# Delay the simple RNN by one more step, give its block input product its own slot, and shift the expert windows to match

A Trainium2 kernel in raw Bass, reviewed for correctness before it was run.

## The reference

~~~python
import numpy as np
import jax
import jax.numpy as jnp
def _softmax(x, axis=-1):
    return jax.nn.softmax(x, axis=axis)
def _gelu(x):
    return jax.nn.gelu(x, approximate=True)
def _silu(x):
    return jax.nn.silu(x)
def _sigmoid(x):
    return jax.nn.sigmoid(x)
def _layernorm(x, axis=-1, eps=1e-05):
    m = jnp.mean(x, axis=axis, keepdims=True)
    v = jnp.var(x, axis=axis, keepdims=True)
    return (x - m) / jnp.sqrt(v + eps)
def _scatter_add(tgt, idx, src, axis=0):
    return tgt.at[idx].add(src)
def _segment_sum(src, seg, n):
    return jax.ops.segment_sum(src, seg, n)
kernel_name = 'mk_cond_resid_d4_seqx_r4_8253bb'
def setup_inputs(seed: int=0):
    np.random.seed(seed)
    _w = jnp.asarray
    def _rec_inputs():
        import jax
        import jax.numpy as jnp
        _rk = jax.random.key(seed)
        x = -0.000125 + 0.9999 * jax.random.normal(jax.random.fold_in(_rk, 1), (8, 256, 256), jnp.float32)
        _lenS = 256 - jax.random.randint(jax.random.fold_in(_rk, 7), (8,), 0, max(1, 256 // 4) + 1, jnp.int32)
        _lenS2 = 256 - jax.random.randint(jax.random.fold_in(_rk, 8), (8,), 0, max(1, 256 // 4) + 1, jnp.int32)
        cond_1024 = -0.00493535 + 1.00056 * jax.random.normal(jax.random.fold_in(_rk, 11), (8, 256), jnp.float32)
        return (x, cond_1024)
    x, cond_1024 = _rec_inputs()
    def _L0_cond_setup():
        import jax, jax.numpy as jnp
        import numpy as np
        import math
        D = 256
        H = 256
        key = jax.random.key(seed)
        k1, k2, k3, k4 = jax.random.split(key, 4)
        x = jax.random.normal(k1, (64, 128, D), dtype=jnp.float32)
        h0 = jax.random.normal(k2, (64, H), dtype=jnp.float32)
        Wx = jax.random.normal(k3, (D, 4 * H), dtype=jnp.float32) / math.sqrt(D)
        Wh = jax.random.normal(k4, (H, 4 * H), dtype=jnp.float32) / math.sqrt(H)
        b = jnp.zeros((4 * H,), dtype=jnp.float32)
        return {'x': x, 'h0': h0, 'Wx': Wx, 'Wh': Wh, 'b': b}
    _L0_cond_all = _L0_cond_setup()
    _L0_cond_in = {k: v for k, v in _L0_cond_all.items() if k in ('Wx', 'Wh', 'b')}
    del _L0_cond_all
    def _L1_cond_setup():
        import jax, jax.numpy as jnp
        import numpy as np
        N, T, D, H = (128, 128, 256, 256)
        key = jax.random.key(seed)
        k1, k2, k3, k4 = jax.random.split(key, 4)
        x = jax.random.normal(k1, (N, T, D), dtype=jnp.float32)
        h0 = jax.random.normal(k2, (N, H), dtype=jnp.float32)
        Wx = jax.random.normal(k3, (D, H), dtype=jnp.float32) / np.sqrt(D)
        Wh = jax.random.normal(k4, (H, H), dtype=jnp.float32) / np.sqrt(H)
        b = jnp.zeros((H,), dtype=jnp.float32)
        return {'x': x, 'h0': h0, 'Wx': Wx, 'Wh': Wh, 'b': b}
    _L1_cond_all = _L1_cond_setup()
    _L1_cond_in = {k: v for k, v in _L1_cond_all.items() if k in ('Wx', 'Wh', 'b')}
    del _L1_cond_all
    def _L2_cond_setup():
        import jax, jax.numpy as jnp
        import numpy as np
        NUM_EXPERTS = 4
        TOP_K = 2
        key = jax.random.key(seed)
        ks = jax.random.split(key, 16)
        B, L, D, E, H = (8, 192, 256, NUM_EXPERTS, 1024)
        s = 0.02
        return {'context_c': jax.random.normal(ks[0], (B, L, D), jnp.float32), 'time_cond': jax.random.normal(ks[1], (B, D), jnp.float32), 'gate_w': jax.random.normal(ks[2], (3 * D, E), jnp.float32) * s, 'gate_b': jnp.zeros((E,), jnp.float32), 'time_w': jax.random.normal(ks[3], (D, 2 * E), jnp.float32) * s, 'time_b': jnp.zeros((2 * E,), jnp.float32), 'ew1': jax.random.normal(ks[4], (E, D, H), jnp.float32) * s, 'eb1': jnp.zeros((E, H), jnp.float32), 'ew2': jax.random.normal(ks[5], (E, H, D), jnp.float32) * s, 'eb2': jnp.zeros((E, D), jnp.float32), 'sw1': jax.random.normal(ks[6], (D, H), jnp.float32) * s, 'sb1': jnp.zeros((H,), jnp.float32), 'sw2': jax.random.normal(ks[7], (H, D), jnp.float32) * s, 'sb2': jnp.zeros((D,), jnp.float32)}
    _L2_cond_all = _L2_cond_setup()
    _L2_cond_in = {k: v for k, v in _L2_cond_all.items() if k in ('gate_w', 'gate_b', 'time_w', 'time_b', 'ew1', 'eb1', 'ew2', 'eb2', 'sw1', 'sb1', 'sw2', 'sb2')}
    del _L2_cond_all
    def _L3_cond_setup():
        import jax, jax.numpy as jnp
        import numpy as np
        import math
        N, T, D, H = (64, 128, 256, 256)
        key = jax.random.key(seed)
        k1, k2, k3, k4 = jax.random.split(key, 4)
        x = jax.random.normal(k1, (N, T, D), dtype=jnp.float32)
        h0 = jax.random.normal(k2, (N, H), dtype=jnp.float32)
        Wx = jax.random.normal(k3, (D, 4 * H), dtype=jnp.float32) / math.sqrt(D)
        Wh = jax.random.normal(k4, (H, 4 * H), dtype=jnp.float32) / math.sqrt(H)
        b = jnp.zeros((4 * H,), dtype=jnp.float32)
        return {'x': x, 'h0': h0, 'Wx': Wx, 'Wh': Wh, 'b': b}
    _L3_cond_all = _L3_cond_setup()
    _L3_cond_in = {k: v for k, v in _L3_cond_all.items() if k in ('Wx', 'Wh', 'b')}
    del _L3_cond_all
    return {'x': x, 'cond_1024': cond_1024, 'L0_cond_Wx': _L0_cond_in['Wx'], 'L0_cond_Wh': _L0_cond_in['Wh'], 'L0_cond_b': _L0_cond_in['b'], 'L1_cond_Wx': _L1_cond_in['Wx'], 'L1_cond_Wh': _L1_cond_in['Wh'], 'L1_cond_b': _L1_cond_in['b'], 'L2_cond_gate_w': _L2_cond_in['gate_w'], 'L2_cond_gate_b': _L2_cond_in['gate_b'], 'L2_cond_time_w': _L2_cond_in['time_w'], 'L2_cond_time_b': _L2_cond_in['time_b'], 'L2_cond_ew1': _L2_cond_in['ew1'], 'L2_cond_eb1': _L2_cond_in['eb1'], 'L2_cond_ew2': _L2_cond_in['ew2'], 'L2_cond_eb2': _L2_cond_in['eb2'], 'L2_cond_sw1': _L2_cond_in['sw1'], 'L2_cond_sb1': _L2_cond_in['sb1'], 'L2_cond_sw2': _L2_cond_in['sw2'], 'L2_cond_sb2': _L2_cond_in['sb2'], 'L3_cond_Wx': _L3_cond_in['Wx'], 'L3_cond_Wh': _L3_cond_in['Wh'], 'L3_cond_b': _L3_cond_in['b']}
def reference(x, cond_1024, L0_cond_Wx, L0_cond_Wh, L0_cond_b, L1_cond_Wx, L1_cond_Wh, L1_cond_b, L2_cond_gate_w, L2_cond_gate_b, L2_cond_time_w, L2_cond_time_b, L2_cond_ew1, L2_cond_eb1, L2_cond_ew2, L2_cond_eb2, L2_cond_sw1, L2_cond_sb1, L2_cond_sw2, L2_cond_sb2, L3_cond_Wx, L3_cond_Wh, L3_cond_b):
    import jax
    import jax.numpy as jnp
    def _L0_cond_ref(x, h0, Wx, Wh, b):
        import jax, jax.numpy as jnp
        import numpy as np
        import math
        D = 256
        H = 256
        xz = jnp.einsum('ntd,dk->ntk', x, Wx) + b
        c0 = jnp.zeros_like(h0)
        def step(carry, xz_t):
            prev_h, prev_c = carry
            z = xz_t + prev_h @ Wh
            ai, af, ao, ag = jnp.split(z, 4, axis=1)
            i = jax.nn.sigmoid(ai)
            f = jax.nn.sigmoid(af)
            o = jax.nn.sigmoid(ao)
            g = jnp.tanh(ag)
            next_c = f * prev_c + i * g
            next_h = o * jnp.tanh(next_c)
            return ((next_h, next_c), next_h)
        _, hs = jax.lax.scan(step, (h0, c0), jnp.swapaxes(xz, 0, 1))
        return jnp.swapaxes(hs, 0, 1)
    def _L1_cond_ref(x, h0, Wx, Wh, b):
        import jax, jax.numpy as jnp
        import numpy as np
        N, T, D, H = (128, 128, 256, 256)
        xp = jnp.einsum('ntd,dh->nth', x, Wx) + b
        def step(prev_h, xp_t):
            next_h = jnp.tanh(xp_t + prev_h @ Wh)
            return (next_h, next_h)
        _, h = jax.lax.scan(step, h0, jnp.swapaxes(xp, 0, 1))
        return jnp.swapaxes(h, 0, 1)
    def _L2_cond_ref(context_c, time_cond, gate_w, gate_b, time_w, time_b, ew1, eb1, ew2, eb2, sw1, sb1, sw2, sb2):
        import jax, jax.numpy as jnp
        import numpy as np
        NUM_EXPERTS = 4
        TOP_K = 2
        B, L, D = context_c.shape
        E, K = (NUM_EXPERTS, TOP_K)
        L_head = L_wrist = L // 3
        head = context_c[:, :L_head]
        wrist = context_c[:, L_head:L_head + L_wrist]
        proprio = context_c[:, L_head + L_wrist:]
        full_agg = context_c.mean(axis=1)
        hp_agg = jnp.concatenate([head, proprio], axis=1).mean(axis=1)
        wp_agg = jnp.concatenate([wrist, proprio], axis=1).mean(axis=1)
        gate_in = jnp.concatenate([full_agg, hp_agg, wp_agg], axis=-1)
        gate_logits = gate_in @ gate_w + gate_b
        mod = jax.nn.silu(time_cond) @ time_w + time_b
        scale, shift = jnp.split(mod, 2, axis=-1)
        gate_logits = gate_logits * (1.0 + scale) + shift
        gate_scores = jax.nn.softmax(gate_logits, axis=-1)
        topk_w, topk_i = jax.lax.top_k(gate_scores, K)
        topk_w = topk_w / (topk_w.sum(axis=-1, keepdims=True) + 1e-08)
        onehot = (topk_i[..., None] == jnp.arange(E)[None, None, :]).astype(context_c.dtype)
        w_be = jnp.sum(topk_w[..., None] * onehot, axis=1)
        mask = np.ones((E, L), dtype=np.float32)
        mask[1, L_head:L_head + L_wrist] = 0.0
        mask[2, :L_head] = 0.0
        mask = jnp.asarray(mask)
        out = jnp.zeros_like(context_c)
        for e in range(E):
            h = jax.nn.gelu(context_c @ ew1[e] + eb1[e], approximate=True)
            y = h @ ew2[e] + eb2[e]
            out = out + w_be[:, e][:, None, None] * mask[e][None, :, None] * y
        shared = jax.nn.gelu(context_c @ sw1 + sb1, approximate=True) @ sw2 + sb2
        return out + shared
    def _L3_cond_ref(x, h0, Wx, Wh, b):
        import jax, jax.numpy as jnp
        import numpy as np
        import math
        N, T, D, H = (64, 128, 256, 256)
        Hdim = h0.shape[1]
        c0 = jnp.zeros_like(h0)
        xW = jnp.einsum('ntd,dk->tnk', x, Wx) + b
        def step(carry, xw_t):
            prev_h, prev_c = carry
            a = xw_t + prev_h @ Wh
            i = jax.nn.sigmoid(a[:, :Hdim])
            f = jax.nn.sigmoid(a[:, Hdim:2 * Hdim])
            o = jax.nn.sigmoid(a[:, 2 * Hdim:3 * Hdim])
            g = jnp.tanh(a[:, 3 * Hdim:])
            next_c = f * prev_c + i * g
            next_h = o * jnp.tanh(next_c)
            return ((next_h, next_c), next_h)
        _, hs = jax.lax.scan(step, (h0, c0), xW)
        return jnp.transpose(hs, (1, 0, 2))
    x = x + _L0_cond_ref(x, cond_1024, L0_cond_Wx, L0_cond_Wh, L0_cond_b)
    x = x + _L1_cond_ref(x, cond_1024, L1_cond_Wx, L1_cond_Wh, L1_cond_b)
    x = x + _L2_cond_ref(x, cond_1024, L2_cond_gate_w, L2_cond_gate_b, L2_cond_time_w, L2_cond_time_b, L2_cond_ew1, L2_cond_eb1, L2_cond_ew2, L2_cond_eb2, L2_cond_sw1, L2_cond_sb1, L2_cond_sw2, L2_cond_sb2)
    x = x + _L3_cond_ref(x, cond_1024, L3_cond_Wx, L3_cond_Wh, L3_cond_b)
    return x
_drawn_inputs = setup_inputs
def setup_inputs(seed=0):
    import zlib
    import numpy as np
    out = dict(_drawn_inputs(seed))
    spreads = {'L0_cond_b': (0.0, 0.1),
     'L1_cond_b': (0.0, 0.1),
     'L2_cond_gate_b': (0.0, 0.1),
     'L2_cond_time_b': (0.0, 0.1),
     'L2_cond_eb1': (0.0, 0.403),
     'L2_cond_eb2': (0.0, 0.1),
     'L2_cond_sb1': (0.0, 0.267),
     'L2_cond_sb2': (0.0, 0.1),
     'L3_cond_b': (0.0, 0.287)}
    factors = {'L2_cond_gate_w': 2.907}
    for name, (base, spread) in spreads.items():
        noise = np.random.default_rng([zlib.crc32(name.encode()), seed]).standard_normal(out[name].shape)
        drawn = base * np.exp(spread * noise) if base else spread * noise
        out[name] = jnp.asarray(drawn.astype(out[name].dtype))
    for name, factor in factors.items():
        out[name] = (out[name] * factor).astype(out[name].dtype)
    return out
~~~

## The kernel before

This version passed the check below.

Parts that the change does not touch are left out, as marked.

~~~python
from contextlib import ExitStack
import concourse.bass as bass
from concourse import mybir
F32 = mybir.dt.float32
F16 = mybir.dt.float16
I32 = mybir.dt.int32
ALU = mybir.AluOpType
ACT = mybir.ActivationFunctionType
AX_X = mybir.AxisListType.X
P = 128
HALVES = 2
GATES = 4
PARTS = 2
GATE_COLUMN = (3, 1, 0, 2)
CANDIDATE = 3
BLOCK = 32
PASS = 2 * BLOCK
GROUP = 2
SPREAD = 44
PRODUCTS_SLOT = 8
TANH_SCALE = 0.7978845608028654
CUBIC = 0.044715
H_SCALE = 256.0
W_TOP = 2.0 ** 14
def cond_residual_kernel(nc, x, cond_1024, L0_Wx, L0_Wh, L0_b, L1_Wx, L1_Wh, L1_b, gate_w, gate_b, time_w, time_b,
                         ew1, eb1, ew2, eb2, sw1, sb1, sw2, sb2, L3_Wx, L3_Wh, L3_b, out):
    B, T, D = x.shape
    E, _, H = ew1.shape
    assert D == HALVES * P and B == 8 and T % PASS == 0 and L0_Wh.shape == (D, GATES * D)
    PASSES = T // PASS
    BLOCKS = T // BLOCK
    TOK = BLOCK * B
    COLS = HALVES * B
    NE = E + 1
    TILES = H // P
    GPE = TILES // GROUP
    GROUPS = NE * GPE
    THIRD = T // 3
    SPANS = ((0, THIRD), (THIRD, 2 * THIRD), (2 * THIRD, T))
    FILLS = HALVES * GATES // 2
    BANK = 2 * TOK
    assert BANK == 512 and GROUP * TOK == BANK and HALVES * TOK == BANK
    XTILES = TOK // P
    LAG = 3
# ... lines 45 to 50 left out
    MM_PER_ITEM = GROUP * HALVES
    MMS = len(items) * MM_PER_ITEM
    class Window:
        def __init__(self, width):
            self.width = width
            begin = {it: n * MM_PER_ITEM * width // MMS for n, it in enumerate(items)}
            end = {it: (((n + 1) * MM_PER_ITEM - 1) * width) // MMS for n, it in enumerate(items)}
            self.up = [end["up", q] for q in range(GROUPS)]
            self.square = self.up
            self.tanh = self.hid = [step + 2 for step in self.up]
            assert all(self.hid[q] < begin["down", q] for q in range(GROUPS))
            assert all(self.hid[q] <= self.up[q + 2] for q in range(GROUPS - 2))
            self.out = [end["down", GPE * (e + 1) - 1] for e in range(NE)]
        def matmuls(self, w):
            return [n for n in range(MMS) if n * self.width // MMS == w]
    SLOW, FAST, MIDDLE = Window(PASS), Window(BLOCK), Window(SPREAD)
    ROWS = {}
    at = 0
    for name, rows_ in (("eb1", E * TILES), ("sb1", TILES), ("eb2", E * HALVES), ("sb2", HALVES),
                        ("L0_b", GATES * HALVES), ("L1_b", HALVES), ("L3_b", GATES * HALVES), ("cond", B * HALVES)):
        ROWS[name] = at
        at += rows_
    NROWS = at
    with ExitStack() as ctx:
        def sb(name, shape, dt=F32):
            return ctx.enter_context(nc.sbuf_tensor(name, shape, dt))
        def psum(name):
            return ctx.enter_context(nc.psum_tensor(name, [P, 512], F32))
        def sem(name):
            return ctx.enter_context(nc.semaphore(name))
        wx = sb("wx", [P, HALVES, GATES * D])
        wh = sb("wh", [P, HALVES, GATES * D])
        wh16 = sb("wh16", [P, PARTS, HALVES, GATES * D], F16)
        wx1 = sb("wx1", [P, HALVES, D])
        wh1 = sb("wh1", [P, HALVES, D])
        wh1_16 = sb("wh1_16", [P, PARTS, HALVES, D], F16)
# ... lines 87 to 148 left out
        y_dram = nc.dram_tensor("expert_out", [BLOCKS, 1 + NE, P, BANK], F32, kind="Internal").ap()
# ... lines 150 to 158 left out
        z_ready, zs_ready, gates_ready, prod_ready, cell_ready, o_ready, cell_tanh, h_parts, h_ready = (
            sem(n) for n in ("z_ready", "zs_ready", "gates_ready", "prod_ready", "cell_ready", "o_ready",
                             "cell_tanh", "h_parts", "h_ready"))
        rnn_x_ready, rnn_xz_ps, rnn_xz_ready = sem("rnn_x_ready"), sem("rnn_xz_ps"), sem("rnn_xz_ready")
        rnn_z_ready, rnn_zt_ready, rnn_zs_ready, rnn_tanh, rnn_h1_ready, rnn_h_ready = (
            sem(n) for n in ("rnn_z_ready", "rnn_zt_ready", "rnn_zs_ready", "rnn_tanh", "rnn_h1_ready", "rnn_h_ready"))
# ... lines 165 to 174 left out
        block = ctx.enter_context(nc.Block())
        def column(name, n=0):
            return vec[:, ROWS[name] + n:ROWS[name] + n + 1]
        def columns(name, n, start=0):
            return vec[:, ROWS[name] + start:ROWS[name] + start + n]
        def cond_T():
            return columns("cond", COLS).rearrange("p (b h) -> p h b", h=HALVES)
        LAID = 8
        Z_COLS = GATES * PARTS * B
        assert LAID * Z_COLS == 512 and BLOCK % LAID == 0
        def z_of(slot, m):
            first = slot % LAID * Z_COLS
            return z_banks[m][:, first:first + Z_COLS].rearrange("p (g a b) -> p g a b", a=PARTS, b=B)
        def lstm_at(i):
            return not (isinstance(i, int) and i == PASSES)
        def rnn_at(i, s):
            if isinstance(i, int) and not 0 <= PASS * i + s - BLOCK < T:
                return None
            t = s - BLOCK
            return t % BLOCK, (t // BLOCK) % 2, i * PASS + t, 2 * i + t // BLOCK
        def experts_a(i, s):
            if isinstance(i, int) and i == 0:
                return None
            if isinstance(i, int) and i == PASSES:
                return FAST, s, PASSES - 1
            return SLOW, s, i - 1
        FIRST_H3 = 20
        def experts_b(s):
            c = PASSES + s // SPREAD
            return (MIDDLE, s % SPREAD, c) if c < BLOCKS else None
        LOAD_SLOT = 24
        assert all(SPREAD * (c - PASSES + 1) < BLOCK * (c - 2) + LOAD_SLOT for c in range(PASSES, BLOCKS))
        def combine(ops, on, n, parity, k):
            flat = "p t h b -> p (t h) b"
            acc = x2[:, parity].rearrange(flat)
            back = y_back[k - 1].rearrange(flat)
            if k == 1:
                on.wait_ge(y_loaded, 16 * NE * (n + 1))
                if n > 1:
                    on.wait_ge(x3_ready, n - 1)
            if n > 0 or k > 1:
                on.wait_ge(x2_sum, E * n + k - 1)
            ops.tensor_tensor(part[:].rearrange(flat), back, wb[:, k - 1, None, :].to_broadcast([P, 2 * BLOCK, B]),
                              ALU.mult).then_inc(x2_part, 1)
            on.wait_ge(x2_part, E * n + k)
            base = y_back[E].rearrange(flat) if k == 1 else acc
            ops.tensor_tensor(acc, base, part[:].rearrange(flat), ALU.add).then_inc(x2_sum, 1)
        @block.sync
        def _(sp):
            def at(v):
                return v if isinstance(v, int) else sp.snap(v)
            def load_x(n):
                t, taken = at(n % BLOCKS * BLOCK), at(n)
                if not isinstance(n, int) or n > 0:
                    sp.wait_ge(xT_ps, taken)
                for j in range(XTILES):
# ... lines 231 to 250 left out
            sp.dma_start(wh1[:], L1_Wh.rearrange("(k p) n -> p k n", p=P)).then_inc(w1_in, 16)
            sp.dma_start(wx1[:], L1_Wx.rearrange("(k p) n -> p k n", p=P)).then_inc(w1_in, 16)
            for e in range(NE):
                w1 = ew1[e] if e < E else sw1
                w2 = ew2[e] if e < E else sw2
                sp.dma_start(up_w[:, e], w1.rearrange("(k p) n -> p k n", p=P)).then_inc(expert_dma[e], 16)
                sp.dma_start(down_w[:, e], w2.rearrange("(j p) n -> p j n", p=P)).then_inc(expert_dma[e], 16)
# ... lines 258 to 264 left out
            def store_experts(win, w, c):
                for e in range(NE):
                    if w == win.out[e]:
                        c_at = at(c)
                        if e == E:
                            written, count = y_shared, at(c + 1)
                        elif e in (1, 2):
                            written, count = y_masked, at(2 * c + e)
                        else:
                            written, count = y_evac, at(2 * (NE * c + e + 1))
                        sp.wait_ge(written, count)
                        dst = y_dram[bass.ds(c_at, 1), 1 + e].rearrange("a p n -> (a p) n")
                        sp.dma_start(dst, y[:, e].rearrange("p t h b -> p (t h b)")).then_inc(expert_dma[e], 16)
            def body_a(i):
                for s in range(PASS if lstm_at(i) else BLOCK):
                    if lstm_at(i) and s % BLOCK == 0:
                        load_x(2 * i + s // BLOCK + 1)
                    if experts_a(i, s) is not None:
                        store_experts(*experts_a(i, s))
            body_a(0)
            with sp.Fori(1, PASSES) as i:
                body_a(i)
            sp.wait_ge(xz_ps, FILLS * (BLOCKS + 1))
            sp.dma_start(wx[:], L3_Wx.rearrange("(k p) n -> p k n", p=P)).then_inc(wx_in, 16)
            body_a(PASSES)
            def load_block(n):
                if n > 0:
# ... lines 292 to 319 left out
        def _(pe):
            def mm(out_ap, lhsT, rhs, start, stop):
                return nc.tensor.matmul(out_ap, lhsT, rhs, start=start, stop=stop, skip_group_check=True)
            def tb(ap):
                return ap.rearrange("p (t b) -> p t b", b=B)
            def gate_column(gate, m):
# ... lines 326 to 333 left out
            def x_product(fill, r, rhs):
                j, k = r // HALVES, r % HALVES
                m, gate = fill // 2, 2 * (fill % 2) + j
                c = gate_column(gate, m)
                last = mm(tb(bulk[fill % 2][:, j * TOK:(j + 1) * TOK]), wx[:, k, c:c + P], rhs[:, :, k, :],
                          k == 0, k == HALVES - 1)
                if r == 2 * HALVES - 1:
                    last.then_inc(xz_ps, 1)
            def lay_xz(parity, slot, lstm, steps):
                if not (isinstance(steps, int) and steps == 0):
                    pe.wait_ge(zs_ready, HALVES * steps)
                for m in range(HALVES):
                    out_z = z_banks[m][:].rearrange("p (n a b) -> p n a b", a=PARTS, b=B)[:, :, 0]
                    mm(out_z, ident_z[:, lstm], xz[:, parity, m, slot:slot + LAID].rearrange("p t g b -> p (t g) b"),
                       True, False)
            def lstm_step(step, starts, slot):
                for k in range(HALVES):
                    pe.wait_ge(h_ready, HALVES * (step + starts - 1) + k + 1)
                    for m in range(HALVES):
                        zp = z_of(slot, m).rearrange("p g a b -> p g (a b)")
                        for gate in range(GATES):
                            c = gate_column(gate, m)
                            for a in range(PARTS):
                                last = mm(zp[:, gate], wh16[:, a, k, c:c + P], h16[:, k].rearrange("p a b -> p (a b)"),
                                          False, k == a == 1)
                        if k == 1:
                            last.then_inc(z_ready, 1)
            def first_h(bank, n):
                c = gate_column(n % GATES, n // GATES)
                for k in range(HALVES):
                    last = mm(bank[:, n * B:(n + 1) * B], wh[:, k, c:c + P], cond_T()[:, k], k == 0, k == 1)
                if n == GATES * HALVES - 1:
                    last.then_inc(h0_z, 1)
            def rnn_step(slot, parity, done, c):
                if slot == 0:
                    pe.wait_ge(rnn_x_ready, c + 1)
                    for m in range(HALVES):
                        for k in range(HALVES):
                            last = mm(tb(bulk[1][:, m * TOK:(m + 1) * TOK]), wx1[:, k, m * P:(m + 1) * P],
                                      rnn_x[:, parity, :, k, :], k == 0, k == 1)
                    last.then_inc(rnn_xz_ps, 1)
                pe.wait_ge(rnn_h_ready, done + 1)
                for k in range(HALVES):
                    for m in range(HALVES):
                        for a in range(PARTS):
                            last = mm(z1[:, m * PARTS * B:(m + 1) * PARTS * B], wh1_16[:, a, k, m * P:(m + 1) * P],
                                      rnn_h16[:, k].rearrange("p a b -> p (a b)"), k == m == a == 0, k == a == 1)
                last.then_inc(rnn_z_ready, 1)
            def expert_products(win, w, c):
                for n in win.matmuls(w):
                    kind, q = items[n // MM_PER_ITEM]
                    r = n % MM_PER_ITEM
                    e, g = q // GPE, q % GPE
                    if kind == "up":
                        if r == 0 and q == 0:
                            pe.wait_ge(x1_ready, c + 1)
                        if r == 0 and q >= 2:
                            pe.wait_ge(u_ready, GROUPS * c + q - 1)
                        j, k = r // HALVES, r % HALVES
                        last = mm(tb(up_ps[q % 2][:, j * TOK:(j + 1) * TOK]),
                                  up_w[:, e, k, (GROUP * g + j) * P:(GROUP * g + j + 1) * P],
                                  x1[:, bass.ds(c * BLOCK, BLOCK), k, :], k == 0, k == 1)
                        if r == MM_PER_ITEM - 1:
                            last.then_inc(up_done, 1)
                    else:
                        if r == 0:
                            pe.wait_ge(hid_ready, GROUPS * c + q + 1)
                            if g == 0 and e > 0:
                                pe.wait_ge(y_evac, 2 * (NE * c + e))
                        m, j = r // GROUP, r % GROUP
# ... lines 404 to 425 left out
            for m in range(HALVES):
                for k in range(HALVES):
                    last = mm(z1[:, m * B:(m + 1) * B], wh1[:, k, m * P:(m + 1) * P], cond_T()[:, k], k == 0, k == 1)
            last.then_inc(rnn_z_ready, 1)
            pe.wait_ge(first_rnn_ready, 1)
            pe.wait_ge(wh1_split, 1)
            pe.wait_ge(wh_split, 1)
            pe.wait_ge(h0_added, 1)
            lay_xz(0, 0, 0, 0)
            def next_products(n, slot, rhs, with_rnn):
                fill, r = divmod(slot - PRODUCTS_SLOT, 5)
                if 0 <= fill < FILLS and r < 4:
                    if r == 0:
                        if fill == 1 and with_rnn is not None:
                            pe.wait_ge(rnn_xz_ready, with_rnn + 1)
                        if fill >= 2:
                            pe.wait_ge(xz_ready, FILLS * n + fill - 1)
                    x_product(fill, r, rhs)
            def body_a(i):
                for s in range(PASS if lstm_at(i) else BLOCK):
                    slot, parity = s % BLOCK, s // BLOCK
                    if lstm_at(i):
                        lstm_step(PASS * i + s, 1, slot)
                    if isinstance(i, int) and i == 0 and 0 <= s - FIRST_H3 < GATES * HALVES:
                        if s == FIRST_H3:
                            pe.wait_ge(wh_in, 32)
                        first_h(up_ps[0], s - FIRST_H3)
                    if slot == 0:
                        pe.wait_ge(xz_ready, FILLS * (2 * i + parity + 1))
                    r = rnn_at(i, s)
                    if r is not None:
                        rnn_step(*r)
                    if lstm_at(i):
                        n = 2 * i + parity + 1
                        if slot == 2:
                            transposes(n)
                        if slot == PRODUCTS_SLOT:
                            pe.wait_ge(xT_ready, n + 1)
                        next_products(n, slot, xT[:, 1 - parity], None if r is None else r[3])
                    if experts_a(i, s) is not None:
                        expert_products(*experts_a(i, s))
                    if lstm_at(i):
                        if slot == BLOCK - 1:
                            pe.wait_ge(xz_ready, FILLS * (n + 1))
                            lay_xz(1 - parity, 0, 0, PASS * i + s + 1)
                        elif slot % LAID == LAID - 1:
                            lay_xz(parity, slot + 1, 0, PASS * i + s + 1)
            body_a(0)
            for e in range(NE):
                pe.wait_ge(expert_dma[e], 32)
            pe.wait_ge(h0_added, 2)
            with pe.Fori(1, PASSES) as i:
                body_a(i)
            body_a(PASSES)
            pe.wait_ge(gate_params_in, 64)
            pe.wait_ge(rnn_xz_ready, BLOCKS)
            pe.wait_ge(g_dve, 1)
            for n in range(3 * HALVES):
                mm(bulk[0][0:B, 0:E], gate_in[:, n // HALVES, n % HALVES, :], gate_w_sb[:, n, :], n == 0, False)
            mm(bulk[0][0:B, 0:E], ones[0:1, 0:B], gate_b_sb[0:1, :], False, True)
            for n in range(HALVES):
                mm(bulk[1][0:B, 0:2 * E], silu[:, n * B:(n + 1) * B], time_w_sb[:, n, :], n == 0, False)
            mm(bulk[1][0:B, 0:2 * E], ones[0:1, 0:B], time_b_sb[0:1, :], False, True).then_inc(g_pe, 1)
            pe.wait_ge(g_dve, 2)
            mm(bulk[0][:, 0:E * B], ones[0:B, :], spread[:].rearrange("p e b -> p (e b)"), True, True).then_inc(g_pe, 1)
            XB = BLOCKS + 1
            pe.wait_ge(wx_in, 32)
# ... lines 493 to 533 left out
        def _(act):
# ... lines 535 to 549 left out
            def expert_steps(win, w, c):
# ... lines 551 to 555 left out
                for e in range(NE):
                    if w == win.out[e]:
                        act.wait_ge(down_done, NE * c + e + 1)
                        act.wait_ge(expert_dma[e], 32 + 16 * c)
                        for m in range(HALVES):
                            bias = column("eb2", HALVES * e + m) if e < E else column("sb2", m)
                            nc.scalar.activation(y[:, e, :, m, :],
                                                 down_ps[:, m * TOK:(m + 1) * TOK].rearrange("p (t b) -> p t b", b=B),
                                                 ACT.Identity, bias=bias, scale=0.5).then_inc(y_evac, 1)
                for q in range(GROUPS):
                    if w == win.up[q]:
# ... lines 567 to 570 left out
                        for j in range(GROUP):
                            bias = column("eb1", e * TILES + g * GROUP + j) if e < E else column("sb1", g * GROUP + j)
                            last = nc.scalar.activation(u[:, q % 4, j * TOK:(j + 1) * TOK],
                                                        up_ps[q % 2][:, j * TOK:(j + 1) * TOK], ACT.Identity, bias=bias)
                        last.then_inc(u_ready, 1)
                        act.wait_ge(u_ready, GROUPS * c + q + 1)
                        if q >= 2:
                            act.wait_ge(hid_ready, GROUPS * c + q - 1)
                        nc.scalar.activation(inner[:, q % 2], u[:, q % 4], ACT.Square,
                                             scale=CUBIC ** 0.5).then_inc(sq_ready, 1)
            act.wait_ge(vec_ready, 1)
            nc.scalar.activation(silu[:], columns("cond", COLS), ACT.Sigmoid).then_inc(g_act, 1)
            def body_a(i):
                for s in range(PASS if lstm_at(i) else BLOCK):
                    if lstm_at(i):
                        lstm_gates(PASS * i + s, 0)
                    r = rnn_at(i, s)
                    if r is not None:
                        rnn_step(*r)
                    if lstm_at(i):
                        lstm_cell(PASS * i + s)
                    if experts_a(i, s) is not None:
                        expert_steps(*experts_a(i, s))
            body_a(0)
            with act.Fori(1, PASSES) as i:
                body_a(i)
            body_a(PASSES)
            act.wait_ge(g_shifted, 1)
            nc.scalar.activation(gs[:, 12:16], gs[:, 8:12], ACT.Exp).then_inc(g_act, 1)
            for s in range(T):
                lstm_gates(T + s, 2)
                lstm_cell(T + s)
                if experts_b(s) is not None:
                    expert_steps(*experts_b(s))
        @block.vector
        def _(dve):
# ... lines 607 to 650 left out
            def add_first_h(product):
# ... lines 652 to 654 left out
                nc.vector.scalar_tensor_tensor(
                    first[:, :, 1:GATES].rearrange("p h g b -> p h (g b)"),
                    product[:, :, 1:GATES].rearrange("p h g b -> p h (g b)"), 0.5,
                    first[:, :, 1:GATES].rearrange("p h g b -> p h (g b)"), ALU.mult, ALU.add).then_inc(h0_added, 1)
            def z_sum(step, slot, m):
                dve.wait_ge(z_ready, HALVES * step + m + 1)
# ... lines 661 to 665 left out
            def new_cell(step, m):
                dve.wait_ge(prod_ready, HALVES * step + m + 1)
                nc.vector.scalar_tensor_tensor(cell[:, m, 0], prod[:, m, 0], 0.5, prod[:, m, 1], ALU.mult,
                                               ALU.add).then_inc(cell_ready, 1)
            def output_gate(m):
                nc.vector.tensor_scalar(o_scaled[:, m], cell[:, m, GATES], 1.0, H_SCALE / 2, ALU.add,
# ... lines 672 to 680 left out
            def lstm_step(step, slot, rnn):
                z_sum(step, slot, 0)
                z_sum(step, slot, 1)
                if rnn is not None:
                    rnn_z(*rnn)
                gate_products(step, 0)
                if rnn is not None:
                    rnn_sum(*rnn)
                new_cell(step, 0)
                gate_products(step, 1)
                output_gate(0)
                new_cell(step, 1)
                output_gate(1)
                h_high(step, slot, 0)
                if rnn is not None:
                    rnn_high(*rnn)
                h_low(step, slot, 0)
                h_high(step, slot, 1)
                if rnn is not None:
                    rnn_low(*rnn)
                h_low(step, slot, 1)
            def rnn_z(slot, parity, done, c):
                if slot == 0:
                    dve.wait_ge(rnn_xz_ps, c + 1)
                    for m in range(HALVES):
                        last = nc.vector.tensor_scalar(
                            rnn_xz[:, :, m, :], bulk[1][:, m * TOK:(m + 1) * TOK].rearrange("p (t b) -> p t b", b=B),
                            column("L1_b", m), None, ALU.add)
                    last.then_inc(rnn_xz_ready, 1)
                    dve.wait_ge(rnn_xz_ready, c + 1)
                    if isinstance(c, int) and c == 0:
                        then(nc.vector.tensor_tensor(rnn_xz[:, 0].rearrange("p h b -> p (h b)"),
                                                     rnn_xz[:, 0].rearrange("p h b -> p (h b)"), first_rnn[:],
                                                     ALU.add))
                zp = z1[:, 0:COLS * PARTS].rearrange("p (n a b) -> p n a b", a=PARTS, b=B)
                dve.wait_ge(rnn_z_ready, done + 2)
                nc.vector.scalar_tensor_tensor(rnn_zt[:], zp[:, :, 1], unscale[:, 1:2], rnn_xz[:, slot], ALU.mult,
                                               ALU.add).then_inc(rnn_zt_ready, 1)
            def rnn_sum(slot, parity, done, c):
                zp = z1[:, 0:COLS * PARTS].rearrange("p (n a b) -> p n a b", a=PARTS, b=B)
                dve.wait_ge(rnn_zt_ready, done + 1)
                nc.vector.scalar_tensor_tensor(rnn_zs[:], zp[:, :, 0], unscale[:, 1:2], rnn_zt[:], ALU.mult,
                                               ALU.add).then_inc(rnn_zs_ready, 1)
            def rnn_high(slot, parity, done, c):
                dve.wait_ge(rnn_tanh, done + 1)
                nc.vector.tensor_scalar(rnn_h16[:, :, 0], rnn_h[:, parity, slot], H_SCALE, None,
# ... lines 727 to 731 left out
            def take_xT(n, parity):
                dve.wait_ge(xT_ps, n + 1)
                for k in range(HALVES):
                    last = nc.vector.tensor_copy(
                        xT[:, parity, :, k, :].rearrange("p t b -> p b t"),
                        bulk[0][:, k * TOK:(k + 1) * TOK].rearrange("p (b t) -> p b t", t=BLOCK))
                last.then_inc(xT_ready, 1)
            def take_xz(n, fill, parity, bias, gates=(0, 1)):
# ... lines 740 to 755 left out
            def expert_steps(win, w, c):
                for q in range(GROUPS):
                    if w == win.hid[q]:
                        dve.wait_ge(th_done, GROUPS * c + q + 1)
                        nc.vector.scalar_tensor_tensor(hid[:, q % 4], inner[:, q % 2], 1.0, u[:, q % 4],
                                                       ALU.add, ALU.mult).then_inc(hid_ready, 1)
            dve.wait_ge(wh_in, 16)
            find_max(0, wh)
# ... lines 764 to 777 left out
            dve.wait_ge(rnn_z_ready, 1)
            nc.vector.tensor_copy(first_rnn[:], z1[:, 0:COLS]).then_inc(first_rnn_ready, 1)
            nc.vector.memset(rnn_h16[:], 0.0).then_inc(rnn_h_ready, 1)
            def sum_span(n):
                a, b_ = SPANS[n]
                return nc.vector.reduce_sum(sums[:, n].rearrange("p h b -> p (h b)"),
                                            x1[:, a:b_].rearrange("p t h b -> p (h b) t"), AX_X)
            def in_drain(s):
                if s == 1:
                    find_scale(2)
                elif s == 4:
                    split_high(2, wh, wh16).then_inc(high_ready, 1)
                elif s == 7:
                    dve.wait_ge(high_ready, 1)
                    split_low(2, wh, wh16, wh_split)
                elif s in (10, 13):
                    assert SPANS[1][1] <= T - BLOCK
                    dve.wait_ge(x1_ready, BLOCKS - 1)
                    sum_span((s - 10) // 3)
            def body_a(i):
                for s in range(PASS if lstm_at(i) else BLOCK):
                    slot, parity = s % BLOCK, s // BLOCK
                    step = PASS * i + s
                    r = rnn_at(i, s)
                    if lstm_at(i):
                        lstm_step(step, slot, r)
                    elif r is not None:
                        for part_ in (rnn_z, rnn_sum, rnn_high, rnn_low):
                            part_(*r)
                    if lstm_at(i):
                        n = 2 * i + parity + 1
                        if isinstance(i, int) and i == 0 and s == FIRST_H3 + GATES * HALVES:
                            dve.wait_ge(h0_z, 2)
                            nc.vector.tensor_copy(first_h3[:], up_ps[0][:, 0:GATES * COLS]).then_inc(h0_added, 1)
                            dve.wait_ge(wh_in, 32)
                            find_max(2, wh)
                        if slot == 3:
                            take_xT(n, 1 - parity)
                        next_products(n, slot, 1 - parity, "L0_b")
                        if slot == BLOCK - 1:
                            dve.wait_ge(h_parts, PARTS * HALVES * (step + 1))
                            flat = "p t h b -> p (t h b)"
                            nc.vector.scalar_tensor_tensor(rnn_x[:, parity].rearrange(flat), h_seq[:].rearrange(flat),
                                                           1 / H_SCALE, xT[:, parity].rearrange(flat), ALU.mult,
                                                           ALU.add).then_inc(rnn_x_ready, 1)
                    if experts_a(i, s) is not None:
                        expert_steps(*experts_a(i, s))
                    if not lstm_at(i):
                        in_drain(s)
            body_a(0)
            with dve.Fori(1, PASSES) as i:
                body_a(i)
            body_a(PASSES)
            dve.wait_ge(x1_ready, BLOCKS)
            then(sum_span(2))
            head, wrist, proprio = (sums[:, n] for n in range(3))
            lengths = [b_ - a for a, b_ in SPANS]
            then(nc.vector.tensor_tensor(gate_in[:, 1], head, proprio, ALU.add))
            then(nc.vector.tensor_tensor(gate_in[:, 2], wrist, proprio, ALU.add))
            then(nc.vector.tensor_tensor(gate_in[:, 0], gate_in[:, 1], wrist, ALU.add))
            then(nc.vector.tensor_scalar(gate_in[:, 0], gate_in[:, 0], 1.0 / T, None, ALU.mult))
            then(nc.vector.tensor_scalar(gate_in[:, 1], gate_in[:, 1], 1.0 / (lengths[0] + lengths[2]), None, ALU.mult))
# ... lines 840 to 847 left out
            one = gs[:, 40:41]
            then(nc.vector.tensor_copy(mod, bulk[1][0:B, 0:2 * E]))
            then(nc.vector.tensor_scalar(mod[:, 0:E], mod[:, 0:E], 1.0, None, ALU.add))
            then(nc.vector.tensor_tensor(logits, bulk[0][0:B, 0:E], mod[:, 0:E], ALU.mult))
            then(nc.vector.tensor_tensor(logits, logits, mod[:, E:2 * E], ALU.add))
            then(nc.vector.reduce_max(one, logits, AX_X))
            nc.vector.tensor_scalar(shifted, logits, one, None, ALU.subtract).then_inc(g_shifted, 1)
# ... lines 855 to 874 left out
            dve.wait_ge(g_pe, 2)
            nc.vector.tensor_copy(wb[:].rearrange("p e b -> p (e b)"), bulk[0][:, 0:E * B]).then_inc(wb_ready, 1)
            dve.wait_ge(wb_ready, 1)
            for k in range(1, NE):
                combine(nc.vector, dve, 0, 0, k)
            XB = BLOCKS + 1
# ... lines 881 to 886 left out
            def take_out(n):
                dve.wait_ge(out_ps, n + 1)
                if n > 0:
                    dve.wait_ge(stored, 16 * XTILES * n)
                nc.vector.tensor_copy(out_rows[:].rearrange("p j d -> p (j d)"), bulk[0][:]).then_inc(out_ready, 1)
            for s in range(T):
                n, slot = divmod(s, BLOCK)
# ... lines 894 to 910 left out
        def _(pool):
# ... lines 912 to 927 left out
            def expert_steps(win, w, c):
                for q in range(GROUPS):
                    if w == win.square[q]:
# ... lines 931 to 934 left out
                        pool.wait_ge(pool_chain, n + 1)
                        nc.gpsimd.tensor_tensor(v, v, u[:, q % 4], ALU.add).then_inc(poly_done, 1)
                for e in (1, 2, E):
                    if w == win.out[e]:
                        pool.wait_ge(y_evac, 2 * (NE * c + e + 1))
                        if e < E:
                            mask = keep[:, e - 1, bass.ds(c * BLOCK, BLOCK)]
                            nc.gpsimd.tensor_tensor(
                                y[:, e].rearrange("p t h b -> p t (h b)"), y[:, e].rearrange("p t h b -> p t (h b)"),
                                mask[:, :, None].to_broadcast([P, BLOCK, COLS]), ALU.mult).then_inc(y_masked, 1)
                        else:
                            nc.gpsimd.tensor_tensor(
                                y[:, e].rearrange("p t h b -> p (t h b)"), y[:, e].rearrange("p t h b -> p (t h b)"),
                                x1[:, bass.ds(c * BLOCK, BLOCK)].rearrange("p t h b -> p (t h b)"),
                                ALU.add).then_inc(y_shared, 1)
            def body_a(i):
                for s in range(PASS if lstm_at(i) else BLOCK):
                    r = rnn_at(i, s)
                    if r is not None and r[0] == BLOCK - 1:
                        _, parity, done, c = r
                        pool.wait_ge(rnn_tanh, done + 1)
                        nc.gpsimd.tensor_tensor(x1[:, bass.ds(c * BLOCK, BLOCK)].rearrange("p t h b -> p (t h b)"),
                                                rnn_x[:, parity].rearrange("p t h b -> p (t h b)"),
                                                rnn_h[:, parity].rearrange("p t h b -> p (t h b)"),
                                                ALU.add).then_inc(x1_ready, 1)
                    if experts_a(i, s) is not None:
                        expert_steps(*experts_a(i, s))
            spread_max(2)
            body_a(0)
            with pool.Fori(1, PASSES) as i:
                body_a(i)
            body_a(PASSES)
            pool.wait_ge(wb_ready, 1)
            for s in range(T):
                n, slot = divmod(s, BLOCK)
                if slot in (1, 3, 5, 7) and n < BLOCKS - 1:
                    combine(nc.gpsimd, pool, n + 1, (n + 1) % 2, (slot + 1) // 2)
                if experts_b(s) is not None:
                    expert_steps(*experts_b(s))
_INS = ["x", "cond_1024", "L0_cond_Wx", "L0_cond_Wh", "L0_cond_b", "L1_cond_Wx", "L1_cond_Wh", "L1_cond_b",
# ... lines 975 to 977 left out
def kernel(**inputs):
# ... lines 979 to 984 left out
    for name in _INS:
        a = _np.ascontiguousarray(inputs[name])
        arrays[f"in_{name}_dram"] = a
        args.append(nc.dram_tensor(f"in_{name}_dram", a.shape, _mybir.dt.from_np(a.dtype), kind="ExternalInput").ap())
    out = nc.dram_tensor("out_dram", (8, 256, 256), _mybir.dt.float32, kind="ExternalOutput").ap()
# ... lines 990 to 993 left out
~~~

## The change

The L1 recurrence used to start a block in the same step that computed the block's input product `x @ Wx1`, so the matmuls and the bias copy sat on the recurrent path. The RNN now trails the LSTM by `RNN_LAG = BLOCK + 1` steps. `rnn_products` and `take_rnn_xz` run at slot 0, and the block's first recurrent step runs at slot 1. Since `x1` of a block is complete one step later, the expert work starts at step `EXPERTS_FROM = 1`, with a slow window of 63 steps, and the drain pass runs 33 steps.

~~~diff
--- before.py
+++ after.py
@@ -14,8 +14,10 @@
 GATE_COLUMN = (3, 1, 0, 2)
 CANDIDATE = 3
 BLOCK = 32
 PASS = 2 * BLOCK
+RNN_LAG = BLOCK + 1
+EXPERTS_FROM = 1
 GROUP = 2
 SPREAD = 44
 PRODUCTS_SLOT = 8
 TANH_SCALE = 0.7978845608028654
@@ -62,9 +64,9 @@
             assert all(self.hid[q] <= self.up[q + 2] for q in range(GROUPS - 2))
             self.out = [end["down", GPE * (e + 1) - 1] for e in range(NE)]
         def matmuls(self, w):
             return [n for n in range(MMS) if n * self.width // MMS == w]
-    SLOW, FAST, MIDDLE = Window(PASS), Window(BLOCK), Window(SPREAD)
+    SLOW, FAST, MIDDLE = Window(PASS - EXPERTS_FROM), Window(RNN_LAG - EXPERTS_FROM), Window(SPREAD)
     ROWS = {}
     at = 0
     for name, rows_ in (("eb1", E * TILES), ("sb1", TILES), ("eb2", E * HALVES), ("sb2", HALVES),
                         ("L0_b", GATES * HALVES), ("L1_b", HALVES), ("L3_b", GATES * HALVES), ("cond", B * HALVES)):
@@ -187,18 +189,22 @@
             return z_banks[m][:, first:first + Z_COLS].rearrange("p (g a b) -> p g a b", a=PARTS, b=B)
         def lstm_at(i):
             return not (isinstance(i, int) and i == PASSES)
         def rnn_at(i, s):
-            if isinstance(i, int) and not 0 <= PASS * i + s - BLOCK < T:
+            if isinstance(i, int) and not 0 <= PASS * i + s - RNN_LAG < T:
                 return None
-            t = s - BLOCK
+            t = s - RNN_LAG
             return t % BLOCK, (t // BLOCK) % 2, i * PASS + t, 2 * i + t // BLOCK
+        def rnn_products_at(i, s):
+            if s % BLOCK != 0 or (isinstance(i, int) and i == s == 0) or (not lstm_at(i) and s > 0):
+                return None
+            return (s // BLOCK - 1) % 2, 2 * i + s // BLOCK - 1
         def experts_a(i, s):
-            if isinstance(i, int) and i == 0:
+            if (isinstance(i, int) and i == 0) or s < EXPERTS_FROM:
                 return None
             if isinstance(i, int) and i == PASSES:
-                return FAST, s, PASSES - 1
-            return SLOW, s, i - 1
+                return FAST, s - EXPERTS_FROM, PASSES - 1
+            return SLOW, s - EXPERTS_FROM, i - 1
         FIRST_H3 = 20
         def experts_b(s):
             c = PASSES + s // SPREAD
             return (MIDDLE, s % SPREAD, c) if c < BLOCKS else None
@@ -275,9 +281,9 @@
                         sp.wait_ge(written, count)
                         dst = y_dram[bass.ds(c_at, 1), 1 + e].rearrange("a p n -> (a p) n")
                         sp.dma_start(dst, y[:, e].rearrange("p t h b -> p (t h b)")).then_inc(expert_dma[e], 16)
             def body_a(i):
-                for s in range(PASS if lstm_at(i) else BLOCK):
+                for s in range(PASS if lstm_at(i) else RNN_LAG):
                     if lstm_at(i) and s % BLOCK == 0:
                         load_x(2 * i + s // BLOCK + 1)
                     if experts_a(i, s) is not None:
                         store_experts(*experts_a(i, s))
@@ -363,16 +369,16 @@
                 for k in range(HALVES):
                     last = mm(bank[:, n * B:(n + 1) * B], wh[:, k, c:c + P], cond_T()[:, k], k == 0, k == 1)
                 if n == GATES * HALVES - 1:
                     last.then_inc(h0_z, 1)
+            def rnn_products(parity, c):
+                pe.wait_ge(rnn_x_ready, c + 1)
+                for m in range(HALVES):
+                    for k in range(HALVES):
+                        last = mm(tb(bulk[1][:, m * TOK:(m + 1) * TOK]), wx1[:, k, m * P:(m + 1) * P],
+                                  rnn_x[:, parity, :, k, :], k == 0, k == 1)
+                last.then_inc(rnn_xz_ps, 1)
             def rnn_step(slot, parity, done, c):
-                if slot == 0:
-                    pe.wait_ge(rnn_x_ready, c + 1)
-                    for m in range(HALVES):
-                        for k in range(HALVES):
-                            last = mm(tb(bulk[1][:, m * TOK:(m + 1) * TOK]), wx1[:, k, m * P:(m + 1) * P],
-                                      rnn_x[:, parity, :, k, :], k == 0, k == 1)
-                    last.then_inc(rnn_xz_ps, 1)
                 pe.wait_ge(rnn_h_ready, done + 1)
                 for k in range(HALVES):
                     for m in range(HALVES):
                         for a in range(PARTS):
@@ -441,21 +447,23 @@
                         if fill >= 2:
                             pe.wait_ge(xz_ready, FILLS * n + fill - 1)
                     x_product(fill, r, rhs)
             def body_a(i):
-                for s in range(PASS if lstm_at(i) else BLOCK):
+                for s in range(PASS if lstm_at(i) else RNN_LAG):
                     slot, parity = s % BLOCK, s // BLOCK
                     if lstm_at(i):
                         lstm_step(PASS * i + s, 1, slot)
                     if isinstance(i, int) and i == 0 and 0 <= s - FIRST_H3 < GATES * HALVES:
                         if s == FIRST_H3:
                             pe.wait_ge(wh_in, 32)
                         first_h(up_ps[0], s - FIRST_H3)
-                    if slot == 0:
+                    if slot == 0 and (lstm_at(i) or s == 0):
                         pe.wait_ge(xz_ready, FILLS * (2 * i + parity + 1))
                     r = rnn_at(i, s)
                     if r is not None:
                         rnn_step(*r)
+                    if rnn_products_at(i, s) is not None:
+                        rnn_products(*rnn_products_at(i, s))
                     if lstm_at(i):
                         n = 2 * i + parity + 1
                         if slot == 2:
                             transposes(n)
@@ -580,9 +588,9 @@
                                              scale=CUBIC ** 0.5).then_inc(sq_ready, 1)
             act.wait_ge(vec_ready, 1)
             nc.scalar.activation(silu[:], columns("cond", COLS), ACT.Sigmoid).then_inc(g_act, 1)
             def body_a(i):
-                for s in range(PASS if lstm_at(i) else BLOCK):
+                for s in range(PASS if lstm_at(i) else RNN_LAG):
                     if lstm_at(i):
                         lstm_gates(PASS * i + s, 0)
                     r = rnn_at(i, s)
                     if r is not None:
@@ -698,21 +706,22 @@
                 h_high(step, slot, 1)
                 if rnn is not None:
                     rnn_low(*rnn)
                 h_low(step, slot, 1)
+            def take_rnn_xz(c):
+                dve.wait_ge(rnn_xz_ps, c + 1)
+                for m in range(HALVES):
+                    last = nc.vector.tensor_scalar(
+                        rnn_xz[:, :, m, :], bulk[1][:, m * TOK:(m + 1) * TOK].rearrange("p (t b) -> p t b", b=B),
+                        column("L1_b", m), None, ALU.add)
+                last.then_inc(rnn_xz_ready, 1)
+                if isinstance(c, int) and c == 0:
+                    dve.wait_ge(rnn_xz_ready, 1)
+                    then(nc.vector.tensor_tensor(rnn_xz[:, 0].rearrange("p h b -> p (h b)"),
+                                                 rnn_xz[:, 0].rearrange("p h b -> p (h b)"), first_rnn[:], ALU.add))
             def rnn_z(slot, parity, done, c):
                 if slot == 0:
-                    dve.wait_ge(rnn_xz_ps, c + 1)
-                    for m in range(HALVES):
-                        last = nc.vector.tensor_scalar(
-                            rnn_xz[:, :, m, :], bulk[1][:, m * TOK:(m + 1) * TOK].rearrange("p (t b) -> p t b", b=B),
-                            column("L1_b", m), None, ALU.add)
-                    last.then_inc(rnn_xz_ready, 1)
                     dve.wait_ge(rnn_xz_ready, c + 1)
-                    if isinstance(c, int) and c == 0:
-                        then(nc.vector.tensor_tensor(rnn_xz[:, 0].rearrange("p h b -> p (h b)"),
-                                                     rnn_xz[:, 0].rearrange("p h b -> p (h b)"), first_rnn[:],
-                                                     ALU.add))
                 zp = z1[:, 0:COLS * PARTS].rearrange("p (n a b) -> p n a b", a=PARTS, b=B)
                 dve.wait_ge(rnn_z_ready, done + 2)
                 nc.vector.scalar_tensor_tensor(rnn_zt[:], zp[:, :, 1], unscale[:, 1:2], rnn_xz[:, slot], ALU.mult,
                                                ALU.add).then_inc(rnn_zt_ready, 1)
@@ -794,9 +803,9 @@
                     assert SPANS[1][1] <= T - BLOCK
                     dve.wait_ge(x1_ready, BLOCKS - 1)
                     sum_span((s - 10) // 3)
             def body_a(i):
-                for s in range(PASS if lstm_at(i) else BLOCK):
+                for s in range(PASS if lstm_at(i) else RNN_LAG):
                     slot, parity = s % BLOCK, s // BLOCK
                     step = PASS * i + s
                     r = rnn_at(i, s)
                     if lstm_at(i):
@@ -821,8 +830,10 @@
                                                            1 / H_SCALE, xT[:, parity].rearrange(flat), ALU.mult,
                                                            ALU.add).then_inc(rnn_x_ready, 1)
                     if experts_a(i, s) is not None:
                         expert_steps(*experts_a(i, s))
+                    if rnn_products_at(i, s) is not None:
+                        take_rnn_xz(rnn_products_at(i, s)[1])
                     if not lstm_at(i):
                         in_drain(s)
             body_a(0)
             with dve.Fori(1, PASSES) as i:
@@ -947,9 +958,9 @@
                                 y[:, e].rearrange("p t h b -> p (t h b)"), y[:, e].rearrange("p t h b -> p (t h b)"),
                                 x1[:, bass.ds(c * BLOCK, BLOCK)].rearrange("p t h b -> p (t h b)"),
                                 ALU.add).then_inc(y_shared, 1)
             def body_a(i):
-                for s in range(PASS if lstm_at(i) else BLOCK):
+                for s in range(PASS if lstm_at(i) else RNN_LAG):
                     r = rnn_at(i, s)
                     if r is not None and r[0] == BLOCK - 1:
                         _, parity, done, c = r
                         pool.wait_ge(rnn_tanh, done + 1)
~~~

## The check

The check is the build for the chip, then a run in the instruction-level simulator with its race detector on. The run must end, and the outputs must be finite and agree with the reference within bounds. The ways it can end:

A. it passes
B. a data race: two accesses to the same memory (SBUF, PSUM or DRAM) that nothing orders, a PSUM bank conflict among them
C. a semaphore race: a wait that different increments can meet, or an increment or clear that is not ordered with a wait and can change what the wait sees
D. deadlock or hang: instructions wait on each other for ever, whether the build finds the cycle, the simulator stops, or the run times out
E. NaN or inf turns up in an output or on the way
F. wrong values: finite, but they differ from the reference by more than the check allows
G. a read of memory that was never written or still holds another tile's data, or an access out of bounds
H. the build refuses the kernel: no space, an operand or instruction that the hardware rules do not allow, or a check of the builder such as low-precision accumulation
I. the chip stops the program with an error

## The review, before the run

**Index arithmetic.** With T = 256 there are 4 passes and 8 blocks.
- In a loop pass at s=0, `t = -33` gives slot 31, parity 0, block 2i-2, done 64i-33.
- s=1 gives slot 0, parity 1, block 2i-1. s=33 gives slot 0, parity 0, block 2i.
- Pass 0 starts at s=33. Pass 4 covers s=0..32, which is slot 31 of block 6 and then all of block 7.
- All five engines take `PASS if lstm_at(i) else RNN_LAG`, so no engine stops a step early.

**Products.** `rnn_products_at` yields block 0 at (0,32), blocks 1 to 6 inside the loop and block 7 at (4,0). It yields nothing at (0,0) or (4,32). That makes eight increments each of `rnn_xz_ps` and `rnn_xz_ready`, which matches `pe.wait_ge(rnn_xz_ready, BLOCKS)`. `rnn_x_ready` reaches c+1 at slot 31 of block c, one step before PE waits for it, and the parities agree.

**Bank `bulk[1]`.** Before the products, PE waits `xz_ready` for all four fills. The new guard `(lstm_at(i) or s == 0)` drops the wait at (4,32), where the target would be 40 and no product follows. Fill 1 reuses the bank at slot 13 behind `rnn_xz_ready >= with_rnn + 1`. There `r[3]` is the block whose product was just taken: 2i-1 at s=13 and 2i at s=45. In pass 0, s=13 has no RNN and no earlier product.

**`rnn_xz`, a single buffer.** At slot 0, `rnn_z` of the old block reads row 31, and later in that step `take_rnn_xz` overwrites the buffer. Both are on VectorE, and `rnn_sum` waits `rnn_zt_ready` in between. In the other direction, `rnn_z` at slot 0 waits `rnn_xz_ready >= c + 1`. The Trainium skill's VectorE page says same-engine order alone does not protect a read after write, so this wait matters and it was kept. The block-0 `first_rnn` add is still wrapped in `then` and completes a step before its reader.

**`rnn_x` against the pool's read.** This deserves the least trust, because VectorE's write has no explicit wait for the pool.
- The pool now reads block c at slot 0 of block c+2. VectorE rewrites that parity at slot 31 of block c+2, so the gap fell from 32 steps to 31.
- The order runs pool add, later `poly_done`, ScalarE tanh, `th_done`, VectorE `hid`.
- For an add at s=0, `hid[0]` is at w=3, so s=4, before s=31.
- For an add at s=32, about eight groups follow (assuming the alternating up/down item list), and their `hid` steps come before s=63.
- The earlier version had the same chain.

`rnn_h` keeps its distance, since its write and read shift together.

**`x1`.** Pass 1 needs block 0, which the pool adds at (1,0). PE waits `x1_ready >= 1` at (1,1), and every producer is earlier in each engine's program. The drain's `x1_ready >= BLOCKS - 1` at s=10 needs block 6, added at (4,0). Block 7 comes at (4,32), before the final wait.

**Windows.** The item list is not shown. Assuming ups lead downs by `LAG = 3`, width 63 gives `up` = 1, 2, 4, 5, 9 for the first five groups.
- `hid[0]` = 3 is below down 0 at 6, and `hid[19]` = 58 is below down 19 at 61.
- `hid[0]` = 3 <= `up[2]` = 4, and `hid[1]` = 4 <= `up[3]` = 5, so the asserts hold.
- The last output is at w=62, s=63. The fast window keeps width 32 and ends at s=32.

**Deadlock.** At slot 0, PE issues the LSTM step, the RNN step and then the products. VectorE runs the LSTM and RNN parts, the experts and then `take_rnn_xz`. Nothing PE waits for before the products comes after `take_rnn_xz`. The pool's add waits only for that step's tanh, and ScalarE issues it before its expert work.

**Safe.** Symbolic `2 * i + s // BLOCK - 1` uses the same forms as existing expressions. Matmul start flags, dtypes, scales and `rnn_h16` handling are unchanged, and no new memory is allocated.

Chances: A 88%, B 4%, C 1%, D 3%, E 0.5%, F 1.5%, G 0.5%, H 1%, I 0.5%.

Forecast: A

## The result

The version passed the check.

## An earlier try

An earlier version of this change deadlocked:

~~~text
DeadlockException: Deadlock detected!
simulate(): machine quiescent with 20 timeline(s) still parked — deadlock:
  core 0 I-19387: parked on SemWait { wait: SyncWait { sync_type: semaphore, id: 141, ant_name: Some("rnn_zs_ready"), wait_mode: sem_ge_imm, wait_value: Some(256), wait_reg: None }, receive_overhead_ns: 8 }
  core 0 I-19389: parked on DeviceAcquire { device: Engine { engine: Activation, component: WAIT_STAGE }, role: OTHER, parts: DeviceParts { mask: 65535, mode: 0 } }
  core 0 I-205: parked on SemWait { wait: SyncWait { sync_type: semaphore, id: 156, ant_name: Some("y_shared"), wait_mode: sem_ge_imm, wait_value: Some(4), wait_reg: None }, receive_overhead_ns: 0 }
  core 0 I-27745: parked on SemWait { wait: SyncWait { sync_type: semaphore, id: 139, ant_name: Some("rnn_z_ready"), wait_mode: sem_ge_imm, wait_value: Some(257), wait_reg: None }, receive_overhead_ns: 7 }
  core 0 I-27747: parked on DeviceAcquire { device: Engine { engine: DVE, component: WAIT_STAGE }, role: OTHER, parts: DeviceParts { mask: 65535, mode: 0 } }
  core 0 I-27749: parked on DeviceAcquire { device: Engine { engine: DVE, component: WAIT_STAGE }, role: OTHER, parts: DeviceParts { mask: 65535, mode: 0 } }
[cut]
~~~

From that version to this one:

~~~diff
--- before.py
+++ after.py
@@ -189,19 +189,19 @@
             return z_banks[m][:, first:first + Z_COLS].rearrange("p (g a b) -> p g a b", a=PARTS, b=B)
         def lstm_at(i):
             return not (isinstance(i, int) and i == PASSES)
         def rnn_at(i, s):
             if isinstance(i, int) and not 0 <= PASS * i + s - RNN_LAG < T:
                 return None
             t = s - RNN_LAG
             return t % BLOCK, (t // BLOCK) % 2, i * PASS + t, 2 * i + t // BLOCK
         def rnn_products_at(i, s):
-            if s % BLOCK != 0 or (isinstance(i, int) and i == s == 0):
+            if s % BLOCK != 0 or (isinstance(i, int) and i == s == 0) or (not lstm_at(i) and s > 0):
                 return None
             return (s // BLOCK - 1) % 2, 2 * i + s // BLOCK - 1
         def experts_a(i, s):
             if (isinstance(i, int) and i == 0) or s < EXPERTS_FROM:
                 return None
             if isinstance(i, int) and i == PASSES:
                 return FAST, s - EXPERTS_FROM, PASSES - 1
             return SLOW, s - EXPERTS_FROM, i - 1
         FIRST_H3 = 20
@@ -450,19 +450,19 @@
             def body_a(i):
                 for s in range(PASS if lstm_at(i) else RNN_LAG):
                     slot, parity = s % BLOCK, s // BLOCK
                     if lstm_at(i):
                         lstm_step(PASS * i + s, 1, slot)
                     if isinstance(i, int) and i == 0 and 0 <= s - FIRST_H3 < GATES * HALVES:
                         if s == FIRST_H3:
                             pe.wait_ge(wh_in, 32)
                         first_h(up_ps[0], s - FIRST_H3)
-                    if slot == 0:
+                    if slot == 0 and (lstm_at(i) or s == 0):
                         pe.wait_ge(xz_ready, FILLS * (2 * i + parity + 1))
                     r = rnn_at(i, s)
                     if r is not None:
                         rnn_step(*r)
                     if rnn_products_at(i, s) is not None:
                         rnn_products(*rnn_products_at(i, s))
                     if lstm_at(i):
                         n = 2 * i + parity + 1
                         if slot == 2:
~~~

## Why

**The last drain step, which the earlier try decides.** With `RNN_LAG = 33`, pass 4 has a step s=32. It is a slot 0 with recurrent work but no LSTM work.

In the earlier try, PE met `if slot == 0:` there and waited for `xz_ready` >= 4·(8+1+1) = 40. Elsewhere phase A asks for no more than 36, at (3,63) and at (4,0). A further fill could only come from the L3 work, which PE issues after `body_a(PASSES)`.

In PE's program that wait stands before `rnn_step` of (4,32), so PE held back the very step the others needed:
- VectorE was parked on `rnn_z_ready` at 257, which is `done + 2` for done = 64·4+32−33 = 255.
- The wait on `rnn_zs_ready` at 256 belongs to the same step.
- Pool's `pool.wait_ge(rnn_tanh, done + 1)` comes before its expert work of that step, which would give `y_shared` its fourth increment. The store's parked `y_shared` >= 4 fits this.

PE's and Pool's own entries are not among the lines printed. That PE stood at the wait for 40 is therefore inferred from code order and these values.

The present guard `if slot == 0 and (lstm_at(i) or s == 0):` keeps the wait for 36 at (4,0) and drops the one for 40.

**The second guard.** Without `(not lstm_at(i) and s > 0)`, step (4,32) would also call `rnn_products(0, 8)`. That waits for `rnn_x_ready` >= 9, but there are only two increments in each of four passes, so 8. This call comes after `rnn_step`, so the dump, with step 255 still missing, points to the first wait. Either guard alone should still hang (not run).

**Product counts.** The calls give c = 0 at (0,32), 1 to 6 in the loop and 7 at (4,0). Eight increments meet `pe.wait_ge(rnn_xz_ready, BLOCKS)`.

**`rnn_xz`, one buffer.** At slot 0, `rnn_z` of the old block reads row 31. `rnn_sum` then waits for `rnn_zt_ready`, so the read is complete before `take_rnn_xz` writes. In the next step `dve.wait_ge(rnn_xz_ready, c + 1)` orders the new read. Calling `take_rnn_xz` before the LSTM and RNN work of the step would put the next block's product under step 31 (not run).

**`bulk[1]`.** Fill 1 at slot 13 waits for `rnn_xz_ready` >= `with_rnn + 1`. At s=13, `r[3]` is 2i−1 and at s=45 it is 2i, the block just taken. The slot-0 products follow the wait for all four fills.

**`rnn_x`.** Pool reads block c at slot 0 of block c+2, and VectorE rewrites that parity at slot 31, now 31 steps later instead of 32. VectorE's write has no explicit wait for Pool's add. The order runs through a later Pool instruction's `poly_done`, then `th_done`, then `hid`. The Trainium skill's GPSIMD page says a core starts the next instruction after its share of the last and that completion needs all eight cores, so the later completion covers the add. The race detector found nothing.

**Expert windows.** Widths 63 and 32, each entered at s=1, end at s=63 and s=32, the last steps that run. Leaving `- EXPERTS_FROM` out of the two widths would put the last outputs one step past the end (not run).

**Not settled.** The item list, `take_xz` and the recurrent `rnn_low` are not printed, and neither is any time, so whether the change is faster is open.

## On a chip

No run on a chip is shown. The simulator pass covers values and ordering in its model; whether the extra step of lag shortens the run is not shown. The review's chain for the reuse of `rnn_x` rests on a Pool instruction's completion covering the one before it, which the GPSIMD page supports in general but nothing shown measures for this kernel.

## The review in hindsight

The forecast was right. The deciding step was evaluating both new conditions at (4,32): the products yield "nothing at (0,0) or (4,32)", and the guard "drops the wait at (4,32), where the target would be 40 and no product follows". Those are the two places where the earlier try differs, and the number 40 is the one PE could not have reached.

The review also counted eight products against `pe.wait_ge(rnn_xz_ready, BLOCKS)` and resolved `r[3]` at s=13 and s=45, which closes the `bulk[1]` question.

One real gap remains in the place it trusted least. The chain "pool add, later `poly_done`" takes for granted that a later Pool instruction's completion means the earlier add has finished reading `rnn_x`. The GPSIMD page supports that link, but the review did not state it. "About eight groups follow" was not counted out either.

## What to carry to other kernels

When a stage is delayed by one step, the drain can gain a step that earlier conditions never saw. Evaluate every `slot == 0` style condition at that step, on each engine, and compare each wait's target with the largest count the semaphore can reach there; here 40 against 36, and 9 against 8. A wait that cannot be met, left in front of an instruction that other engines wait for, stops those engines too, so read the parked values back into a step number and look at what precedes that step on the engine that should have signalled.
